# A change to a kernel

A Trainium2 kernel in raw Bass. Each change is traced through the code before it is run; then its result is given, and at the end why.

## The inputs

From the reference program:

~~~python
kernel_name = 'mk_gnn_preln_d2_gnn_r16_b1b9ad'
~~~

The reference program's inputs, by name, type and shape:

~~~text
x: float32 [6250, 160]
src: int32 [200000]
dst: int32 [200000]
edge_attr_16: float32 [200000, 16]
edge_attr_4: float32 [200000, 4]
node_vec1: float32 [6250, 1]
L0_gnn_gamma_s: float32 [64]
L0_gnn_beta_s: float32 [64]
L0_gnn_gamma_v: float32 [32]
L0_gnn_Ws_src: float32 [64, 64]
L0_gnn_Wv_src: float32 [32, 32]
L0_gnn_Ws_dst: float32 [64, 64]
L0_gnn_Wv_dst: float32 [32, 32]
L0_gnn_W_rbf: float32 [16, 224]
L0_gnn_W_alpha: float32 [96, 64]
L0_gnn_alpha_dot: float32 [1, 4, 16]
L0_gnn_Ws_val: float32 [96, 64]
L0_gnn_Wv_val: float32 [128, 32]
L0_gnn_Wg: float32 [64, 32]
L0_gnn_w2_ss: float32 [64]
L0_gnn_w2_sv: float32 [64]
L0_gnn_w2_vs: float32 [32]
L0_gnn_w2_vv0: float32 [32]
L0_gnn_w2_vv1: float32 [32]
L0_gnn_Ws_vlin: float32 [96, 64]
L0_gnn_Wv_vlin: float32 [128, 32]
L0_gnn_Wps: float32 [64, 64]
L0_gnn_Wpv: float32 [32, 32]
L1_gnn_Wfc1: float32 [16, 64]
L1_gnn_Wfc2: float32 [64, 192]
L1_gnn_Wsc0: float32 [64, 64]
L1_gnn_Wsc1: float32 [32, 32]
L1_gnn_Wl1_0: float32 [64, 64]
L1_gnn_Wl1_1: float32 [32, 32]
L1_gnn_Wl2_s: float32 [96, 64]
L1_gnn_Wl2_v: float32 [96, 32]
L1_gnn_Wa: float32 [96, 1]
~~~

## The kernel

This version passes the check below. Parts that the changes do not touch are left out, as marked.

~~~python
import math
from contextlib import ExitStack
import numpy as np
import concourse.bass as bass
from concourse import mybir
F32 = mybir.dt.float32
I32 = mybir.dt.int32
ALU = mybir.AluOpType
ACT = mybir.ActivationFunctionType
AX = mybir.AxisListType
P = 128
N_NODES, N_EDGES = 6250, 200000
CS, CV, NB, HEADS, AS, AV = 64, 32, 16, 4, 16, 8
D = CS + 3 * CV
TILES = 4
GE = TILES * P
NG = -(-N_EDGES // GE)
NG_PAD = 392
GROUP_ROWS = 98
NT = -(-N_NODES // P)
CH = 7
NCH = NT // CH
NODES_PAD = NT * P
STATE_ROWS = 50 * P
HW = 1 + AS + 3 * AV
SW = HEADS * (1 + HW)
QW = CS + 1 + 3 * CV + 1
LEAST = -1e30
EPS = 1e-5
R2, R3 = 1 / math.sqrt(2.0), 1 / math.sqrt(3.0)
MAX_W = 50 * NG_PAD
class Chain:
    def __init__(self, eng, sem, per_round):
        self.eng, self.sem, self.per, self.base, self.k = eng, sem, per_round, 0, 0
    def begin(self, round_):
        self.base, self.k = round_ * self.per, 0
    def end(self):
        assert self.k == self.per, self.k
    def step(self, instruction):
        self.k += 1
        instruction.then_inc(self.sem, 1)
        self.eng.wait_ge(self.sem, self.base + self.k)
def wait_apart(eng, sem, value, tick):
    eng.wait_ge(sem, value)
    eng.sem_inc(tick, 1)
def build(nc, ins, out):
    ctx = ExitStack()
    with ctx:
        ctx.enter_context(nc.allow_non_contiguous_dma(reason="small tables, once"))
        program(nc, ctx, ins, out)
def program(nc, ctx, A, out):
    def sb(name, shape, dt=F32):
        return ctx.enter_context(nc.sbuf_tensor(name, shape, dt))
    def sem(name):
        return ctx.enter_context(nc.semaphore(name))
    def dram(name, shape, dt=F32):
        return nc.dram_tensor(name, shape, dt, kind="Internal").ap()
    src_tab = dram("src_tab", (NODES_PAD, D))
    dst_tab = dram("dst_tab", (NODES_PAD, D))
    f_tab = dram("f_tab", (NODES_PAD, CS + D))
    state = dram("state", (STATE_ROWS, SW))
    sums = dram("sums", (STATE_ROWS, QW))
    group_dram = dram("group_dram", (2, NG_PAD))
    ident = sb("ident", [P, P])
    iota_row = sb("iota_row", [P, P])
    iota_col = sb("iota_col", [P, 1])
    least_bc = sb("least_bc", [P, NG_PAD])
    window_from = sb("window_from", [1, NG_PAD + 8], I32)
# ... lines 69 to 75 stand in the diff
    gam_s = sb("gam_s", [P, CS])
    bet_s = sb("bet_s", [P, CS])
    gam_v = sb("gam_v", [P, CV])
    w_n0s = sb("w_n0s", [64, 2 * CS])
    w_n0v = sb("w_n0v", [96, 6 * CV])
    w_n1s = sb("w_n1s", [64, 2 * CS])
    w_n1v = sb("w_n1v", [96, 6 * CV])
    w_out_a = sb("w_out_a", [P, D])
    w_out_b = sb("w_out_b", [CV, D])
    w_fc1 = sb("w_fc1", [NB, 64])
    w_f01 = sb("w_f01", [64, P])
    w_f3 = sb("w_f3", [64, 96])
    w_f2 = sb("w_f2", [64, 96])
    w_c1 = sb("w_c1", [P, 97])
    w_c2 = sb("w_c2", [96, 65])
    w_c3 = sb("w_c3", [96, 96])
    attr = sb("attr", [P, NT])
    psum = [ctx.enter_context(nc.psum_tensor(f"bank_pair_{i}", [P, 1024], F32)) for i in range(4)]
    def heads(ap):
        return ap.rearrange("p (h c) -> p h c", h=HEADS)
    with ExitStack() as sx:
        def tmp(name, shape, dt=F32):
            return sx.enter_context(nc.sbuf_tensor(name, shape, dt))
        s_zero, s_load, s_ident, s_scale, s_gate, s_gatec = (sem(n) for n in (
            "s_zero", "s_load", "s_ident", "s_scale", "s_gate", "s_gatec"))
        s_dst, s_ext, s_extw, s_row, s_sc, s_init, s_initd, s_meta = (sem(n) for n in (
            "s_dst", "s_ext", "s_extw", "s_row", "s_sc", "s_init", "s_initd", "s_meta"))
        val_t = tmp("val_t", [CS, CS + 3 * CV])
        wg = tmp("wg", [CS, CV])
        scale5 = tmp("scale5", [P, 5])
        fac5 = tmp("fac5", [P, 5])
        dst_g = tmp("dst_g", [GROUP_ROWS, NG_PAD // GROUP_ROWS, GE], I32)
        ext_i = tmp("ext_i", [GROUP_ROWS, 2, NG_PAD // GROUP_ROWS])
        row = tmp("row", [1, 2, NG_PAD])
        cnt_f = tmp("cnt_f", [1, NG_PAD])
        cnt_i = tmp("cnt_i", [1, NG_PAD], I32)
        scan_a = tmp("scan_a", [1, NG_PAD])
        scan_b = tmp("scan_b", [1, NG_PAD])
        init_state = tmp("init_state", [P, 10, SW])
        iota_i = tmp("iota_i", [P, P], I32)
        iota_ci = tmp("iota_ci", [P, 1], I32)
        n_load = [0]
        with nc.Block() as block:
            @block.sync
            def _(sp):
                sp.dma_start(dst_g[:], A["dst_rows"].rearrange("(c p) e -> p c e", p=GROUP_ROWS)).then_inc(s_dst, 16)
                sp.wait_ge(s_zero, 1)
                def put(to, frm):
                    sp.dma_start(to, frm).then_inc(s_load, 16)
                    n_load[0] += 16
                put(idx_all[:], A["idx"].rearrange("g p c -> p g c"))
                put(adot[:], A["alpha_dot"].partition_broadcast(P))
                put(gam_s[:], A["gamma_s"].partition_broadcast(P))
                put(bet_s[:], A["beta_s"].partition_broadcast(P))
                put(gam_v[:], A["gamma_v"].partition_broadcast(P))
                put(attr[:], A["node_attr"])
                Wr = A["W_rbf"]
# ... lines 133 to 148 stand in the diff
                put(w_msg[64:128, 0, 0:32], Wv[0:64, :])
                put(w_msg[0:64, 1, 32:64], Wv[0:64, :])
                put(w_msg[64:128, 1, 64:96], Wv[0:64, :])
                for j in range(3):
                    r = slice(32 * j, 32 * j + 32)
                    u, w = 32 * ((j + 2) % 3), 32 * ((j + 1) % 3)
                    put(w_msg[r, 2, 96:160], Ws[64:96, :])
                    put(w_msg[r, 2, 192:256], Wa[64:96, :])
                    put(w_msg[r, 3, r], Wv[64:96, :])
                    put(w_msg[r, 4, u:u + 32], Wv[96:128, :])
                    put(w_msg[r, 5, w:w + 32], Wv[96:128, :])
                put(val_t[:, 0:64], A["Ws_val_t"][:, 0:64])
                for j in range(3):
                    put(val_t[:, 64 + 32 * j:96 + 32 * j], A["Ws_val_t"][:, 64:96])
                put(wg[:], A["Wg"])
                for b, r, _, source, first, axis, vec, vfirst in value_pieces():
                    to = heads(w_val[r:r + 32, b, :])
                    frm = A[source][first:first + 32, :]
                    if axis is None:
                        put(to[:, :, 0:AS], frm.rearrange("p (h c) -> p h c", h=HEADS))
                    else:
                        put(to[:, :, AS + AV * axis:AS + AV * axis + AV], frm.rearrange("p (h c) -> p h c", h=HEADS))
                    put(scale5[r:r + 32, b:b + 1], A[vec][vfirst:vfirst + 32, :])
                put(w_n0s[:, 0:64], A["Ws_src"])
                put(w_n0s[:, 64:128], A["Ws_dst"])
                put(w_n1s[:, 0:64], A["Wl1_0"])
                put(w_n1s[:, 64:128], A["Wsc0"])
                for j in range(3):
                    r = slice(32 * j, 32 * j + 32)
                    q = slice(96 + 32 * j, 128 + 32 * j)
                    put(w_n0v[r, r], A["Wv_src"])
                    put(w_n0v[r, q], A["Wv_dst"])
                    put(w_n1v[r, r], A["Wl1_1"])
                    put(w_n1v[r, q], A["Wsc1"])
                for h in range(HEADS):
                    rows = [(40 * h, AS, A["Wps"][AS * h:AS * h + AS, :], 0)]
                    rows += [(40 * h + AS + AV * x, AV, A["Wpv"][AV * h:AV * h + AV, :], CS + CV * x) for x in range(3)]
                    for r, n, frm, c in rows:
                        cut = min(max(P - r, 0), n)
                        width = frm.shape[1]
                        if cut:
                            put(w_out_a[r:r + cut, c:c + width], frm[0:cut, :])
                        if cut < n:
                            put(w_out_b[r + cut - P:r + n - P, c:c + width], frm[cut:n, :])
                put(w_fc1[:], A["Wfc1"])
                put(w_f01[:], A["Wfc2"][:, 0:128])
                put(w_c1[0:64, 0:64], A["Wl2_s"][0:64, :])
                put(w_c1[0:64, 64:65], A["Wa"][0:64, :])
                put(w_c1[64:128, 65:97], A["Wl2_v"][0:64, :])
                for j in range(3):
                    r = slice(32 * j, 32 * j + 32)
                    put(w_f3[:, r], A["Wfc2"][:, 160:192])
                    put(w_f2[:, r], A["Wfc2"][:, 128:160])
                    put(w_c2[r, 0:64], A["Wl2_s"][64:96, :])
                    put(w_c2[r, 64:65], A["Wa"][64:96, :])
                    put(w_c3[r, r], A["Wl2_v"][64:96, :])
                sp.wait_ge(s_ext, 2)
                for k in range(2):
                    sp.dma_start(group_dram[k, :].rearrange("(c p) -> p c", p=GROUP_ROWS), ext_i[:, k, :]).then_inc(s_extw, 16)
                sp.wait_ge(s_extw, 32)
                sp.dma_start(row[:], group_dram.rearrange("k g -> (k g)").unsqueeze(0).rearrange("o (k g) -> o k g", k=2)).then_inc(s_row, 16)
                sp.dma_start(least_bc[:], group_dram[0, :].partition_broadcast(P)).then_inc(s_meta, 16)
                sp.wait_ge(s_init, 1)
                for i in range(5):
                    sp.dma_start(state[i * 10 * P:(i + 1) * 10 * P, :].rearrange("(a p) c -> p a c", p=P), init_state[:]).then_inc(s_initd, 16)
                    sp.dma_start(sums[i * 10 * P:(i + 1) * 10 * P, :].rearrange("(a p) c -> p a c", p=P), init_state[:, :, 4:4 + QW]).then_inc(s_initd, 16)
                sp.wait_ge(s_initd, 160)
                sp.wait_ge(s_meta, 16)
                sp.wait_ge(s_load, n_load[0])
            @block.gpsimd
            def _(pool):
# ... lines 220 to 233 left out
            def _(dve):
                for t in (w_edge, w_msg, w_val, w_n0v, w_n1v, w_out_a, w_out_b, w_c1, w_c3):
# ... lines 236 to 316 left out
        def tmp(name, shape, dt=F32):
            return sx.enter_context(nc.sbuf_tensor(name, shape, dt))
# ... lines 319 to 323 left out
        both = tmp("both", [P, 2, CH, D])
        stats = tmp("stats", [P, 3, CH])
        S = {n: sem("n0_" + n) for n in ("x", "var", "std", "node", "tr", "trc", "pj", "pjc", "ch", "tick", "out")}
# ... lines 327 to 367 left out
                    for k in range(3):
                        act.wait_ge(S["var"], it * 3 + k + 1)
                        nc.scalar.activation(stats[:, 1, :], stats[:, 1, :], ACT.Sqrt).then_inc(S["std"], 1)
                    project_act(act, it, both, S)
            @block.tensor
            def _(pe):
                with pe.Fori(0, NCH) as it:
                    project_pe(pe, it, node, w_n0s, w_n0v, S)
    layer0(nc, ctx, A, locals())
    node1(nc, ctx, A, locals())
    layer1(nc, ctx, A, locals())
    node2(nc, ctx, A, locals(), out)
def value_pieces():
    out = []
    for k in range(4):
        for j in range(3):
            r = 32 * j
            if k == 0:
                out.append((0, r, 1.0, "Wv_vlin", 64, j, "w2_vs", 0))
            elif j == k - 1:
                out.append((k, r, R3, "Ws_vlin", 64, None, "w2_vv0", 0))
            elif k - 1 == (j + 1) % 3:
                out.append((k, r, R2, "Wv_vlin", 96, (j + 2) % 3, "w2_vv1", 0))
            else:
                out.append((k, r, -R2, "Wv_vlin", 96, (j + 1) % 3, "w2_vv1", 0))
        for b, r, first in ((k, 96, 0), (4, 32 * k, 32)):
            if k == 0:
                out.append((b, r, 1.0, "Ws_vlin", first, None, "w2_ss", first))
            else:
                out.append((b, r, 1.0, "Wv_vlin", first, k - 1, "w2_sv", first))
    return out
def first_window(eng, window_from, g):
    at = slice(g, g + 1) if isinstance(g, int) else bass.ds(g, 1)
    return eng.value_load(window_from[0:1, at], min_val=0, max_val=MAX_W)
def more_windows(eng, first, end, body):
    with eng.If(first + 1 < end):
        with eng.Fori(first + 1, end) as w:
            body(w)
def schedule(step):
    def run(eng):
        step(0, 0, 0, True, False, False)
        step(1, 1, 0, True, True, False)
        with eng.Fori(1, NG // 2) as i:
            step(i * 2, 0, i, True, True, True)
            step(i * 2 + 1, 1, i, True, True, True)
        for g in range(NG // 2 * 2, NG):
            step(g, g % 2, g // 2, True, True, True)
        step(NG, NG % 2, NG // 2, False, True, True)
        step(NG + 1, (NG + 1) % 2, (NG + 1) // 2, False, False, True)
    return run
def mid_use(slot, use):
    return use if slot == 1 else use - 1
def group_of(ap, g):
    return ap[g] if isinstance(g, int) else ap[bass.ds(g, 1)].squeeze(0)
def layer0(nc, ctx, A, K):
    (ident, iota_row, iota_col, least_bc, window_from, idx_all, w_edge, w_msg, w_val, adot, psum, state,
     src_tab, dst_tab) = (K[n] for n in (
        "ident", "iota_row", "iota_col", "least_bc", "window_from", "idx_all", "w_edge", "w_msg", "w_val",
        "adot", "psum", "state", "src_tab", "dst_tab"))
    s = {n: ctx.enter_context(nc.semaphore("l0_" + n)) for n in (
        "edge0", "edge1", "wide0", "wide1", "got0", "got1", "summed", "scaled", "turned", "turned_copied",
        "logit_turned", "logit_copied", "value_turned", "weighted", "block_done", "message", "tanh", "relu",
        "gated", "gate", "logit", "logit_step", "value_block", "value", "top", "top_at_edge", "top_read", "far",
        "shifted", "expd", "value_scaled", "rescale", "factors", "window_sum", "merged", "win_step", "dst0", "dst1",
        "state_in", "state_out", "tick", "tick_v", "tick_s", "indexed", "scalars", "at_node", "first_masks",
        "dst_taken", "related", "more_at", "more_masks", "more_dst", "more_step")}
    heads = K["heads"]
    with ExitStack() as sx:
        def tmp(name, shape, dt=F32):
            return sx.enter_context(nc.sbuf_tensor(name, shape, dt))
        idx = [tmp(f"idx{i}", [P, 2 * TILES], I32) for i in range(2)]
# ... lines 439 to 447 stand in the diff
        sT2 = tmp("sT2", [P, GE])
        vT = tmp("vT", [96, GE])
        blocks = tmp("blocks", [P, 6, GE])
        th = tmp("th", [P, TILES, 96])
        rl = tmp("rl", [P, TILES, 64])
        lg = tmp("lg", [P, TILES, 64])
        gated = [tmp(f"gated{i}", [P, TILES, 256]) for i in range(2)]
        gates = tmp("gates", [P, TILES, CV])
        logits = [tmp(f"logits{i}", [P, TILES * HEADS]) for i in range(2)]
        logit_bc = [tmp(f"logit_bc{i}", [P, HEADS, GE]) for i in range(2)]
        vblocks = tmp("vblocks", [P, 5, GE])
        far = tmp("far", [P, GE])
        at_node = [tmp(f"at_node{i}", [P, GE]) for i in range(2)]
        to_node = [tmp(f"to_node{i}", [P, TILES, P]) for i in range(2)]
        M = {"at_node": at_node, "to_node": to_node, "iota_row": iota_row, "dst_more": tmp("dst_more", [P, GE], I32),
             "dst_f": tmp("dst_f", [P, TILES]),
             "rel": tmp("rel", [P, TILES]),
             "first_node": tmp("first_node", [P, 1]),
             "down": tmp("down", [P, 1])}
        junk = tmp("junk", [P, HEADS, GE], mybir.dt.bfloat16)
        top = tmp("top", [P, HEADS])
        shift = tmp("shift", [P, TILES * HEADS])
        vals = tmp("vals", [P, TILES * HEADS, HW])
        st_in = tmp("st_in", [P, SW])
        st_out = tmp("st_out", [P, SW])
        diff = tmp("diff", [P, 2 * HEADS])
        fac = tmp("fac", [P, 2 * HEADS])
        part = tmp("part", [P, 2, HEADS * HW])
        pT, pW, pM, pV = psum
        messages = pM[:].rearrange("p (t c) -> p t c", t=TILES)
        def value_tile(t):
            o = 512 * (t // 2) + D * (t % 2)
            return pV[:, o:o + D]
        win = pV[:, 320:320 + HEADS * HW]
        top_edge = pV[:, 512 + 320:512 + 320 + TILES * HEADS]
        ebank = lambda b: pW[:, 512 * (b % 2):512 * (b % 2) + 512]
        with nc.Block() as block:
# ... lines 485 to 494 stand in the diff
                    wait_apart(sp, s["more_at"], w, s["tick_s"])
                    sp.dma_start(M["dst_more"][:], group_of(A["dst_rows"], g).partition_broadcast(P)).then_inc(s["more_dst"], 16)
                def step(g, slot, use, now, mid, late):
                    if now:
                        if not mid:
                            load_edge(0, 0)
                            load_dst(0, 0)
                        else:
                            wait_apart(sp, s["scaled"], g, s["tick_s"])
                        load_edge(g + 1, 1 - slot)
                        if mid:
                            wait_apart(sp, s["at_node"], g, s["tick_s"])
                        load_dst(g + 1, 1 - slot)
                        if late:
                            wait_apart(sp, s["value_block"], g * 5 - 5, s["tick_s"])
                        y = group_of(A["y"], g)
                        sp.dma_start(y_all[slot][:], y.partition_broadcast(P)).then_inc(s[f"wide{slot}"], 16)
                        for k in range(4):
                            sp.dma_start(y_quad[slot][32 * k:32 * k + 32, :], y[k, :].partition_broadcast(32)).then_inc(s[f"wide{slot}"], 16)
                    window_rows(nc, sp, g, mid, late, window_from, K["least_i"], state, st_in, st_out, s,
                                load_more_dst)
                sp.sem_inc(s["state_out"], 16)
                schedule(step)(sp)
                total = sp.value_load(window_from[0:1, NG:NG + 1], min_val=1, max_val=MAX_W)
                wait_apart(sp, s["state_out"], total * 16 + 16, s["tick_s"])
                sp.wait_ge(s[f"dst{NG % 2}"], 16 * (NG // 2 + 1))
            @block.gpsimd
            def _(pool):
                def wait(sm, value):
                    wait_apart(pool, sm, value, s["tick"])
                def gather(g, slot, use, fresh):
                    if not fresh:
                        wait(s[f"got{slot}"], use * 128)
                    pool.tensor_copy(idx[slot][:], idx_all[:, bass.ds(g, 1), :].rearrange("p a c -> p (a c)")).then_inc(s["indexed"], 1)
                    wait(s["indexed"], g + 1)
                    if not fresh:
                        wait(s["summed"], g - 1)
                    for t in range(TILES):
                        for buf, table, c in ((got_src, src_tab, t), (got_dst, dst_tab, TILES + t)):
                            pool.indirect_dma_start(
                                out=buf[slot][:, t, :], out_offset=None, in_=table[:, :],
                                in_offset=bass.IndirectOffsetOnAxis(ap=idx[slot][:, c:c + 1], axis=0)
                            ).then_inc(s[f"got{slot}"], 16)
                def combine(g, slot, use, fresh):
                    wait(s[f"got{slot}"], use * 128 + 128)
                    if not fresh:
                        wait(s["turned"], g - 1)
                    twice = [P, TILES, 2, CS]
                    pool.tensor_tensor(msg[slot][:, :, 0:2 * CS].rearrange("p t (k c) -> p t k c", k=2),
                                       got_src[slot][:, :, 0:CS].unsqueeze(2).broadcast_to(twice),
# ... lines 545 to 551 stand in the diff
                def step(g, slot, use, now, mid, late):
                    if now:
                        gather(g + 1, 1 - slot, mid_use(slot, use) + 1 if mid else 0, not mid)
                    if late:
                        more_masks(pool, wait, g - 2, K, s, M, slot, A["dst_rows"])
                    if now:
                        wait(s[f"dst{slot}"], use * 16 + 16)
                        first_masks(pool, wait, g, K, s, M, slot, late, dst_bc[slot])
                        combine(g + 1, 1 - slot, mid_use(slot, use) + 1 if mid else 0, not mid)
                pool.sem_inc(s["window_sum"], 1)
                pool.sem_inc(s["more_step"], 1)
                gather(0, 0, 0, True)
                combine(0, 0, 0, True)
                schedule(step)(pool)
            @block.tensor
            def _(pe):
                def spread_logits(p, slot, h):
                    for t in range(TILES):
                        c = t * HEADS + h
                        last = nc.tensor.transpose(ebank(h)[:, P * t:P * t + P],
                                                   logits[slot][:, c:c + 1].broadcast_to([P, P]), ident[:])
                    last.then_inc(s["logit_turned"], 1)
                def top_to_edges(slot):
                    for t in range(TILES):
                        last = nc.tensor.matmul(top_edge[:, HEADS * t:HEADS * t + HEADS], at_node[slot][:, P * t:P * t + P],
                                                top[:], start=True, stop=True)
                    last.then_inc(s["top_at_edge"], 1)
                def sum_window(w, slot):
                    pe.wait_ge(s["merged"], w + 1)
                    pe.wait_ge(s["value_scaled"], w + 1)
                    for t in range(TILES):
                        last = nc.tensor.matmul(win, to_node[slot][:, t, :],
                                                vals[:, HEADS * t:HEADS * t + HEADS, :].rearrange("p h c -> p (h c)"),
                                                start=t == 0, stop=t == TILES - 1)
                    last.then_inc(s["window_sum"], 1)
                def step(g, slot, use, now, mid, late):
                    other = 1 - slot
                    if mid or late:
                        first = first_window(pe, window_from, g - 1)
                    if late:
                        late_first = first_window(pe, window_from, g - 2)
                    if now:
                        pe.wait_ge(s["summed"], g + 1)
                        for t in range(TILES):
                            c = slice(P * t, P * t + P)
                            nc.tensor.transpose(pT[:, c], msg[slot][:, t, 0:2 * CS], ident[:])
                            last = nc.tensor.transpose(pT[0:96, 512 + P * t:640 + P * t], msg[slot][:, t, 2 * CS:], ident[:])
                        last.then_inc(s["turned"], 1)
                    if mid:
                        pe.wait_ge(s["logit"], g)
                        spread_logits(g - 1, other, 0)
                        spread_logits(g - 1, other, 1)
                    if late:
                        sum_window(late_first, slot)
                        def more(w):
                            pe.wait_ge(s["more_masks"], w + 1)
                            pe.wait_ge(s["top"], w + 2)
                            top_to_edges(slot)
                            sum_window(w, slot)
                        more_windows(pe, late_first, first, more)
                    if mid:
                        pe.wait_ge(s["gated"], g)
                        pe.wait_ge(s["scalars"], g)
                        if now:
                            pe.wait_ge(s["turned_copied"], g + 1)
                        for t in range(TILES):
                            nc.tensor.transpose(pT[:, P * t:P * t + P], gated[other][:, t, 0:P], ident[:])
                            last = nc.tensor.transpose(pT[:, 512 + P * t:640 + P * t], gated[other][:, t, P:2 * P], ident[:])
                        last.then_inc(s["value_turned"], 1)
                        for h in (2, 3):
                            pe.wait_ge(s["logit_copied"], g * 4 - 4 + h - 1)
                            spread_logits(g - 1, other, h)
                    if now:
                        def weigh(b):
                            m = P if b < 2 else 96
                            if b == 0:
                                pe.wait_ge(s["scaled"], g + 1)
                            if b < 2 and mid:
# ... lines 630 to 636 stand in the diff
                            m = P if b < 2 else 96
                            return nc.tensor.matmul(messages[:, t, c0:c1], blocks[0:m, b, P * t:P * t + P],
# ... lines 639 to 650 stand in the diff
                        last.then_inc(s["message"], 1)
                    if mid:
                        pe.wait_ge(s["first_masks"], g)
                        pe.wait_ge(s["top"], first + 2)
                        top_to_edges(other)
                        pe.wait_ge(s["value_block"], g * 5)
                        for t in range(TILES):
                            if t == 2:
                                pe.wait_ge(s["top_read"], first + 1)
                            for b in range(5):
                                last = nc.tensor.matmul(value_tile(t), vblocks[:, b, P * t:P * t + P], w_val[:, b, :],
                                                        start=b == 0, stop=b == 4)
                        last.then_inc(s["value"], 1)
                schedule(step)(pe)
            @block.scalar
            def _(act):
                def make_far(w, slot):
                    act.wait_ge(s["top"], w + 1)
                    nc.scalar.activation(far[:], at_node[slot][:], ACT.Copy, scale=-LEAST, bias=LEAST).then_inc(s["far"], 1)
                def exponentials(w):
                    act.wait_ge(s["window_sum"], w + 1)
                    act.wait_ge(s["shifted"], w + 1)
                    nc.scalar.activation(vals[:, :, 0], shift[:], ACT.Exp).then_inc(s["expd"], 1)
                    act.wait_ge(s["rescale"], w + 1)
                    nc.scalar.activation(fac[:], diff[:], ACT.Exp).then_inc(s["factors"], 1)
                def step(g, slot, use, now, mid, late):
                    other = 1 - slot
                    if now:
                        act.wait_ge(s["turned"], g + 1)
                        if mid:
                            act.wait_ge(s["block_done"], g * 6)
                        nc.scalar.activation(sT2[:], pT[:, 0:512], ACT.Copy)
                        nc.scalar.activation(vT[:], pT[0:96, 512:1024], ACT.Copy).then_inc(s["turned_copied"], 1)
                    if mid:
                        for h in range(HEADS):
                            act.wait_ge(s["logit_turned"], g * 4 - 4 + h + 1)
                            nc.scalar.activation(logit_bc[other][:, h, :], ebank(h), ACT.Copy).then_inc(s["logit_copied"], 1)
                    if late:
                        first = first_window(act, window_from, g - 2)
                        end = first_window(act, window_from, g - 1)
                        def more(w):
                            act.wait_ge(s["more_at"], w + 1)
                            make_far(w, slot)
                            exponentials(w)
                        more_windows(act, first, end, more)
                    if mid:
                        first = first_window(act, window_from, g - 1)
                        act.wait_ge(s["at_node"], g)
                        make_far(first, other)
                    if now:
                        act.wait_ge(s["message"], g + 1)
                        nc.scalar.activation(th[:], messages[:, :, 96:192], ACT.Tanh, scale=0.5).then_inc(s["tanh"], 1)
                        nc.scalar.activation(rl[:], messages[:, :, 192:256], ACT.Relu, scale=0.8).then_inc(s["relu"], 1)
                        act.wait_ge(s["tanh"], g + 1)
                        nc.scalar.activation(gated[slot][:, :, 96:128], th[:, :, 0:32], ACT.Copy, bias=1.0)
                        nc.scalar.activation(gated[slot][:, :, 128:256].rearrange("p t (k c) -> p t k c", k=4),
                                             th[:, :, 32:64].unsqueeze(2).broadcast_to([P, TILES, 4, 32]),
                                             ACT.Copy, bias=1.0).then_inc(s["scalars"], 1)
                    if mid:
                        exponentials(first)
                schedule(step)(act)
            @block.vector
            def _(dve):
                def take_top(w, slot):
                    dve.wait_ge(s["far"], w + 1)
                    dve.sem_inc(s["tick_v"], 1)
                    for h in range(HEADS):
                        last = dve.tensor_tensor_reduce(out=junk[:, h, :], in0=logit_bc[slot][:, h, :], in1=far[:], scale=1.0,
                                                        scalar=LEAST, op0=ALU.add, op1=ALU.max, accum_out=top[:, h:h + 1])
                    last.then_inc(s["top"], 1)
# ... lines 721 to 745 left out
                def step(g, slot, use, now, mid, late):
                    other = 1 - slot
                    if late:
                        first = first_window(dve, window_from, g - 2)
                        end = first_window(dve, window_from, g - 1)
                        merge(first)
# ... lines 752 to 756 left out
                        more_windows(dve, first, end, more)
# ... lines 758 to 762 left out
                    if mid:
                        dve.wait_ge(s[f"wide{other}"], mid_use(slot, use) * 80 + 80)
# ... lines 765 to 769 left out
                    if now:
                        for b in range(6):
# ... lines 772 to 777 left out
                            dve.tensor_tensor(blocks[0:m, b, :], ebank(b)[0:m, :], (sT2 if b < 2 else vT)[0:m, :],
                                              ALU.mult).then_inc(s["block_done"], 1)
                    if mid:
                        first = first_window(dve, window_from, g - 1)
                        dve.wait_ge(s["logit_copied"], g * 4)
                        dve.sem_inc(s["tick_v"], 1)
                        take_top(first, other)
                        shift_logits(first, other)
# ... lines 786 to 800 left out
                    if mid:
                        dve.wait_ge(s["value"], g)
                        scale_values(first)
# ... lines 804 to 806 left out
def window_rows(nc, sp, g, mid, late, window_from, least_i, table, st_in, st_out, s, load_more_dst=None):
    def row_of(q, steps):
        at = slice(q, q + 1) if isinstance(q, int) else bass.ds(q, 1)
# ... lines 810 to 817 left out
    if late:
        first = first_window(sp, window_from, g - 2)
        end = first_window(sp, window_from, g - 1)
        store(first, row_of(g - 2, 0))
        if load_more_dst is not None:
            sp.sem_inc(s["more_dst"], 16)
        def more(w):
            row = row_of(g - 2, w - first)
# ... lines 826 to 829 left out
        more_windows(sp, first, end, more)
    if mid:
        load(first_window(sp, window_from, g - 1), row_of(g - 1, 0))
def relate(pool, wait, g, K, s, M):
    at = slice(g, g + 1) if isinstance(g, int) else bass.ds(g, 1)
# ... lines 835 to 843 left out
def first_masks(pool, wait, g, K, s, M, slot, late, dst_bc):
    at = slice(g, g + 1) if isinstance(g, int) else bass.ds(g, 1)
    if late:
        wait(s["window_sum"], first_window(pool, K["window_from"], g - 1) + 1)
    pool.tensor_copy(M["dst_f"][:], K["idx_all"][:, at, TILES:2 * TILES].rearrange("p a c -> p (a c)")).then_inc(s["dst_taken"], 1)
    wait(s["dst_taken"], g + 1)
    relate(pool, wait, g, K, s, M)
    wait(s["related"], g + 1)
    masks(pool, M, slot, dst_bc, s.get("at_node"), s["first_masks"])
    wait(s["first_masks"], g + 1)
def more_masks(pool, wait, g, K, s, M, slot, dst_rows):
    at = slice(g, g + 1) if isinstance(g, int) else bass.ds(g, 1)
    first = first_window(pool, K["window_from"], g)
    end = first_window(pool, K["window_from"], g + 1)
    def more(w):
        wait(s["window_sum"], w + 1)
        if dst_rows is not None:
            wait(s["more_dst"], w * 16 + 16)
        pool.tensor_copy(M["dst_f"][:], K["idx_all"][:, at, TILES:2 * TILES].rearrange("p a c -> p (a c)")).then_inc(s["more_step"], 1)
        wait(s["more_step"], w * 4 + 2)
# ... lines 864 to 866 left out
        wait(s["more_step"], w * 4 + 3)
        pool.tensor_tensor(M["rel"][:], M["rel"][:], M["down"][:].broadcast_to([P, TILES]), ALU.subtract)
        pool.tensor_tensor(M["first_node"][:], M["first_node"][:], M["down"][:], ALU.add).then_inc(s["more_step"], 1)
        wait(s["more_step"], w * 4 + 4)
        masks(pool, M, slot, None if dst_rows is None else M["dst_more"], s.get("more_at"), s["more_masks"])
        pool.tensor_scalar(M["down"][:], M["down"][:], float(P), None, ALU.add).then_inc(s["more_step"], 1)
        wait(s["more_step"], w * 4 + 5)
        wait(s["more_masks"], w + 1)
    wait(s["more_step"], first * 4 + 1)
# ... lines 876 to 879 left out
    with pool.If(first + 1 < end):
        with pool.Fori(first + 1, end) as w:
            more(w)
def node1(nc, ctx, A, K):
    keep, ident, psum, state, attr = (K[n] for n in ("keep", "ident", "psum", "state", "attr"))
    chunk_rows, normalize, project_pe, project_act = (K[n] for n in ("chunk_rows", "normalize", "project_pe", "project_act"))
    with ExitStack() as sx:
        def tmp(name, shape, dt=F32):
            return sx.enter_context(nc.sbuf_tensor(name, shape, dt))
# ... lines 889 to 898 left out
        both = tmp("both1", [P, 2, CH, D])
        f_out = tmp("f_out", [P, CH, CS + D])
        stats = tmp("stats1", [P, 3, CH])
        S = {n: ctx.enter_context(nc.semaphore("n1_" + n)) for n in (
            "x", "var", "std", "node", "tr", "trc", "pj", "pjc", "ch", "tick", "out", "agg", "at", "atc", "res", "resc", "f")}
        S["nts"] = tmp("nts1", [64, CH * P])
        S["ntv"] = tmp("ntv1", [96, CH * P])
        with nc.Block() as block:
# ... lines 907 to 962 left out
            def _(pe):
                with pe.Fori(0, NCH) as it:
                    pe.wait_ge(S["agg"], it + 1)
                    for t in range(CH):
                        c = slice(t * P, (t + 1) * P)
# ... lines 968 to 971 left out
                    for t in range(CH):
                        c = slice(t * P, (t + 1) * P)
# ... lines 974 to 979 left out
def layer1(nc, ctx, A, K):
# ... lines 981 to 986 left out
    with ExitStack() as sx:
        def tmp(name, shape, dt=F32):
            return sx.enter_context(nc.sbuf_tensor(name, shape, dt))
        idx = [tmp(f"idx1{i}", [P, TILES], I32) for i in range(2)]
        got = [tmp(f"gotf{i}", [P, TILES, CS + D]) for i in range(2)]
        rbf = [tmp(f"rbf{i}", [NB, GE]) for i in range(2)]
        y_scal = [tmp(f"y_scal{i}", [P, GE]) for i in range(2)]
        y_vec = [tmp(f"y_vec{i}", [96, GE]) for i in range(2)]
        y_edge = [tmp(f"y_edge{i}", [P, TILES, 4]) for i in range(2)]
        th = tmp("th1", [64, GE])
        hid = [tmp(f"hid{i}", [64, GE]) for i in range(2)]
        e0T = [tmp(f"e0T{i}", [P, GE]) for i in range(2)]
        e1T = [tmp(f"e1T{i}", [96, GE]) for i in range(2)]
        prod = tmp("prod", [P, 3, GE])
# ... lines 1001 to 1013 left out
        with nc.Block() as block:
            @block.sync
            def _(sp):
                def load_rbf(g, slot):
                    sp.dma_start(rbf[slot][:], group_of(A["rbf"], g)).then_inc(s[f"edge{slot}"], 16)
                def step(g, slot, use, now, mid, late):
                    if now:
# ... lines 1021 to 1027 left out
                        e, y = s[f"wide{slot}"], group_of(A["y"], g)
                        sp.dma_start(y_scal[slot][0:64, :], y[0, :].partition_broadcast(64)).then_inc(e, 16)
                        for x in range(3):
                            sp.dma_start(y_vec[slot][32 * x:32 * x + 32, :], y[x + 1, :].partition_broadcast(32)).then_inc(e, 16)
                        sp.dma_start(y_edge[slot][:], group_of(A["y_edge"], g)).then_inc(e, 16)
# ... lines 1033 to 1037 left out
                sp.wait_ge(s[f"edge{NG % 2}"], 16 * (NG // 2 + 1))
            @block.gpsimd
            def _(pool):
                def wait(sm, value):
                    wait_apart(pool, sm, value, s["tick"])
                def gather(g, slot, use, fresh):
                    if not fresh:
                        wait(s[f"got{slot}"], use * 64)
                    pool.tensor_copy(idx[slot][:], idx_all[:, bass.ds(g, 1), 0:TILES].rearrange("p a c -> p (a c)")).then_inc(s["indexed"], 1)
                    wait(s["indexed"], g + 1)
                    if not fresh:
                        wait(s["turned"], g - 1)
# ... lines 1050 to 1054 left out
                def step(g, slot, use, now, mid, late):
                    if now:
                        gather(g + 1, 1 - slot, mid_use(slot, use) + 1 if mid else 0, not mid)
                    if late:
                        more_masks(pool, wait, g - 2, K, s, M, slot, None)
                    if mid:
                        first_masks(pool, wait, g - 1, K, s, M, 1 - slot, late, None)
# ... lines 1062 to 1067 left out
            def _(pe):
# ... lines 1069 to 1074 left out
                def step(g, slot, use, now, mid, late):
                    other = 1 - slot
                    if late:
                        first = first_window(pe, window_from, g - 2)
# ... lines 1079 to 1082 left out
                    if now:
                        pe.wait_ge(s[f"edge{slot}"], use * 16 + 16)
                        nc.tensor.matmul(raw, K["w_fc1"][:], rbf[slot][:], start=True, stop=True).then_inc(s["hidden_raw"], 1)
                        pe.wait_ge(s[f"got{slot}"], use * 64 + 64)
# ... lines 1087 to 1096 left out
                    if late:
                        pe.wait_ge(s["first_masks"], g - 1)
                        pe.wait_ge(s["edge_value"], g - 1)
                        sum_window(first, slot)
# ... lines 1101 to 1103 left out
                        more_windows(pe, first, end, more)
                    if mid:
                        pe.wait_ge(s["product"], g * 3)
                        pe.wait_ge(s["scaled_product"], g * 2)
                        for t in range(TILES):
                            c = slice(P * t, P * t + P)
# ... lines 1110 to 1115 left out
            def _(act):
                def step(g, slot, use, now, mid, late):
# ... lines 1118 to 1132 left out
            def _(dve):
# ... lines 1134 to 1137 left out
                def step(g, slot, use, now, mid, late):
# ... lines 1139 to 1146 left out
                    if mid:
                        dve.wait_ge(s["weight"], g * 3 - 1)
                        dve.tensor_tensor(prod[0:96, 1, :], pW[0:96, 0:512], e1T[other][:], ALU.mult).then_inc(s["product"], 1)
                        dve.wait_ge(s[f"wide{other}"], mid_use(slot, use) * 80 + 80)
# ... lines 1151 to 1156 left out
                    if late:
                        first = first_window(dve, window_from, g - 2)
                        end = first_window(dve, window_from, g - 1)
                        merge(first)
                        more_windows(dve, first, end, merge)
# ... lines 1162 to 1183 left out
        def tmp(name, shape, dt=F32):
            return sx.enter_context(nc.sbuf_tensor(name, shape, dt))
        S = {n: ctx.enter_context(nc.semaphore("n2_" + n)) for n in ("x0", "x1", "ch", "res", "out0", "out1")}
# ... lines 1187 to 1230 left out
def kernel(**inputs):
# ... lines 1232 to 1234 left out
    pad_e = NG_PAD * GE - N_EDGES
# ... lines 1236 to 1238 left out
    arrays = {
# ... lines 1240 to 1242 left out
        "dst_rows": dst.reshape(NG_PAD, GE),
        "rbf": np.pad(a["edge_attr_16"], ((0, pad_e), (0, 0))).reshape(NG_PAD, GE, NB).transpose(0, 2, 1),
        "y": y.reshape(NG_PAD, GE, 4).transpose(0, 2, 1),
# ... lines 1246 to 1262 left out
~~~

## The check

Each version is built for the chip and then run in the instruction-level simulator with its race detector on. The run must end, and the outputs must be finite and agree with the reference within bounds. A version can fail by a data race, a semaphore race, a deadlock, NaN or inf, wrong values, a read of memory that it has not written, or a refusal by the build. The simulator fills memory that was never written with NaN and refuses most reads of bytes that still belong to an earlier tile. The race detector takes semaphore waits and drains, with what follows from them, as order. Queue order serves between TensorE's matmuls and transposes, except in the row-tile case below; on another engine it does not order a compute instruction's write after an earlier compute instruction's read, whatever the distance. It also counts as data races, when nothing orders them, two engines on one PSUM bank and 32-partition quadrant, reads included; two matmuls from different row tiles of one tiling mode into one bank and quadrant; and two Pool instructions in which different Q7 cores both read or both write the same 16 partitions, the cores being counted from each operand's start partition. A wait on an engine's compute instruction covers its earlier compute instructions. Most reads of SBUF or PSUM bytes last written under another tensor's name are refused, padding included.

## Change 1, to the kernel above

~~~diff
--- before.py
+++ after.py
@@ -69,7 +69,7 @@
     least_i = sb("least_i", [1, NG_PAD], I32)
     idx_all = sb("idx_all", [P, NG_PAD, 2 * TILES], I32)
     keep = sb("keep", [P, NT, D])
-    w_edge = sb("w_edge", [64, 6, P])
+    w_edge = sb("w_edge", [P, 3, P])
     w_msg = sb("w_msg", [P, 6, 256])
     w_val = sb("w_val", [P, 5, D])
     adot = sb("adot", [P, HEADS * AS])
@@ -133,16 +133,19 @@
                 o_ss, o_sv, o_vs, o_vv0, o_vv1 = 0, CS, 2 * CS, 2 * CS + CV, 2 * CS + 2 * CV
                 def edge_rows(k):
                     return slice(NB * k, NB * k + NB)
-                put(w_edge[edge_rows(0), 0, 0:64], Wr[:, o_ss:o_ss + 64])
-                put(w_edge[edge_rows(1), 0, 64:128], Wr[:, o_sv:o_sv + 64])
-                put(w_edge[edge_rows(2), 1, 0:64], Wr[:, o_sv:o_sv + 64])
-                put(w_edge[edge_rows(3), 1, 64:128], Wr[:, o_sv:o_sv + 64])
+                def edge_block(b):
+                    return lambda k: (slice(64 * (b % 2) + NB * k, 64 * (b % 2) + NB * k + NB), b // 2)
+                first, second = edge_block(0), edge_block(1)
+                put(w_edge[first(0) + (slice(0, 64),)], Wr[:, o_ss:o_ss + 64])
+                put(w_edge[first(1) + (slice(64, 128),)], Wr[:, o_sv:o_sv + 64])
+                put(w_edge[second(2) + (slice(0, 64),)], Wr[:, o_sv:o_sv + 64])
+                put(w_edge[second(3) + (slice(64, 128),)], Wr[:, o_sv:o_sv + 64])
                 for j in range(3):
-                    c = slice(32 * j, 32 * j + 32)
-                    put(w_edge[edge_rows(j + 1), 2, c], Wr[:, o_vv0:o_vv0 + 32])
-                    put(w_edge[edge_rows(0), 3, c], Wr[:, o_vs:o_vs + 32])
-                    put(w_edge[edge_rows((j + 1) % 3 + 1), 4, c], Wr[:, o_vv1:o_vv1 + 32])
-                    put(w_edge[edge_rows((j + 2) % 3 + 1), 5, c], Wr[:, o_vv1:o_vv1 + 32])
+                    c = (slice(32 * j, 32 * j + 32),)
+                    put(w_edge[edge_block(2)(j + 1) + c], Wr[:, o_vv0:o_vv0 + 32])
+                    put(w_edge[edge_block(3)(0) + c], Wr[:, o_vs:o_vs + 32])
+                    put(w_edge[edge_block(4)((j + 1) % 3 + 1) + c], Wr[:, o_vv1:o_vv1 + 32])
+                    put(w_edge[edge_block(5)((j + 2) % 3 + 1) + c], Wr[:, o_vv1:o_vv1 + 32])
                 Wa, Ws, Wv = A["W_alpha"], A["Ws_val"], A["Wv_val"]
                 put(w_msg[0:64, 0, 96:160], Ws[0:64, :])
                 put(w_msg[0:64, 0, 192:256], Wa[0:64, :])
@@ -439,9 +442,9 @@
         got_src = [tmp(f"got_src{i}", [P, TILES, D]) for i in range(2)]
         got_dst = [tmp(f"got_dst{i}", [P, TILES, D]) for i in range(2)]
         msg = [tmp(f"msg{i}", [P, TILES, CS + D]) for i in range(2)]
-        rbf4 = [tmp(f"rbf4{i}", [64, GE]) for i in range(2)]
-        y16 = [tmp(f"y16{i}", [64, GE]) for i in range(2)]
-        edge = [tmp(f"edge{i}", [64, GE]) for i in range(2)]
+        rbf4 = [tmp(f"rbf4{i}", [P, GE]) for i in range(2)]
+        y16 = [tmp(f"y16{i}", [P, GE]) for i in range(2)]
+        edge = [tmp(f"edge{i}", [P, GE]) for i in range(2)]
         y_all = [tmp(f"y_all{i}", [P, 4, GE]) for i in range(2)]
         y_quad = [tmp(f"y_quad{i}", [P, GE]) for i in range(2)]
         dst_bc = [tmp(f"dst_bc{i}", [P, GE], I32) for i in range(2)]
@@ -485,10 +488,10 @@
             @block.sync
             def _(sp):
                 def load_edge(g, slot):
-                    for k in range(4):
+                    for k in range(8):
                         rows = slice(NB * k, NB * k + NB)
                         sp.dma_start(rbf4[slot][rows, :], group_of(A["rbf"], g)).then_inc(s[f"edge{slot}"], 16)
-                        sp.dma_start(y16[slot][rows, :], group_of(A["y"], g)[k, :].partition_broadcast(NB)).then_inc(s[f"edge{slot}"], 16)
+                        sp.dma_start(y16[slot][rows, :], group_of(A["y"], g)[k % 4, :].partition_broadcast(NB)).then_inc(s[f"edge{slot}"], 16)
                 def load_dst(g, slot):
                     sp.dma_start(dst_bc[slot][:], group_of(A["dst_rows"], g).partition_broadcast(P)).then_inc(s[f"dst{slot}"], 16)
                 def load_more_dst(g, w):
@@ -545,7 +548,7 @@
                                        got_dst[slot][:, :, 0:CS].unsqueeze(2).broadcast_to(twice), ALU.add)
                     pool.tensor_tensor(msg[slot][:, :, 2 * CS:], got_src[slot][:, :, CS:D], got_dst[slot][:, :, CS:D],
                                        ALU.add).then_inc(s["summed"], 1)
-                    wait(s[f"edge{slot}"], use * 128 + 128)
+                    wait(s[f"edge{slot}"], use * 256 + 256)
                     if not fresh:
                         wait(s["weighted"], g * 6 - 6)
                     pool.tensor_tensor(edge[slot][:], rbf4[slot][:], y16[slot][:], ALU.mult).then_inc(s["scaled"], 1)
@@ -630,7 +633,8 @@
                                 pe.wait_ge(s["logit_copied"], g * 4 - 1 + b)
                             if b >= 2:
                                 pe.wait_ge(s["block_done"], g * 6 + b - 1)
-                            nc.tensor.matmul(ebank(b)[0:m, :], w_edge[:, b, 0:m], edge[slot][:], start=True,
+                            r = slice(64 * (b % 2), 64 * (b % 2) + 64)
+                            nc.tensor.matmul(ebank(b)[0:m, :], w_edge[r, b // 2, 0:m], edge[slot][r, :], start=True,
                                              stop=True).then_inc(s["weighted"], 1)
                         def add_block(t, b):
                             c0, c1 = ((0, 256), (32, 96), (96, 256), (0, 96), (0, 96), (0, 96))[b]
@@ -639,12 +643,14 @@
                                                     w_msg[0:m, b, c0:c1], start=b == 0, stop=b == 5)
                         weigh(0)
                         weigh(1)
-                        for b in range(6):
+                        for b in range(0, 6, 2):
                             if b < 4:
+                                weigh(b + 3)
                                 weigh(b + 2)
-                            pe.wait_ge(s["block_done"], g * 6 + b + 1)
+                            pe.wait_ge(s["block_done"], g * 6 + b + 2)
                             for t in (0, 2):
                                 add_block(t, b)
+                                add_block(t, b + 1)
                         for t in (1, 3):
                             for b in range(6):
                                 last = add_block(t, b)
~~~

### Trace

1. The hunks in order, without judgement.
 - `w_edge` goes from `[64, 6, P]` to `[P, 3, P]`.
 - The `put`s into `w_edge` use `edge_block(b)`: partitions `64*(b%2)+16k`, middle index `b//2`.
 - `rbf4`, `y16`, `edge` grow from 64 to 128 partitions, two slots each.
 - `load_edge` runs 8 trips instead of 4, with `y` row `k % 4`; semaphores `edge0`, `edge1`.
 - `combine` waits for `use * 256 + 256` instead of `use * 128 + 128`.
 - `weigh(b)` takes rows `64*(b%2)` onward of `w_edge` and `edge`, index `b // 2`; its output stays `ebank(b)`; semaphore `weighted`.
 - The PE loop steps by two: `weigh(b + 3)`, then `weigh(b + 2)`, then one wait on `block_done` for two blocks, then `add_block` for both.

2. Weight layout. For b=1, k=2, `second(2)` gives partitions 64+32=96 to 112, index 0. For b=4, j=0, `edge_block(4)(2)` gives partitions 32 to 48, index 2. For b=5, j=0, k=3: partitions 112 to 128, index 2. The largest index is 5//2=2, inside 3. Blocks b and b+1 of one pair share an index but lie in different halves, so no `put` overwrites another. `w_edge` is in the list `for t in (w_edge, w_msg, ...)` on the vector engine; the body of that loop is left out, and the list still names the whole tensor. `n_load` counts each `put`, so the final `s_load` wait adapts.

3. Edge rows. With k=0..7, rows 16k to 16k+16 cover 0 to 128 of both tensors. Partition 64+16k holds `y[k]`, because (k+4)%4=k, which matches the weight halves. Each group adds 8*2*16=256 to `edge{slot}`. At use 0 the wait is 256, at use 1 it is 512, and at use 195 it is 50176; each is exactly the full count of that load. Could the next load into the slot mix into that count? `load_edge(g + 1, ...)` follows `wait_apart(sp, s["scaled"], g, ...)`: group g-1, the previous user of that slot, has then been multiplied, and its own wait consumed the whole earlier count. No ceiling for a semaphore value is asserted here.

4. Pool multiplication. `edge[slot][:]`, `rbf4[slot][:]` and `y16[slot][:]` are all 128-partition SBUF operands starting at 0, and every partition is written by the DMAs. The guard for overwriting `edge[slot]` is `wait(s["weighted"], g * 6 - 6)`. For group g=2 this is 6, all six weigh matmuls of group 0; the total per group is still six. The reordering inside a group does not disturb this guard.

5. PE operand legality. `w_edge[r, b // 2, 0:m]` and `edge[slot][r, :]` both start at partition 0 or 64, with K=64, and the output is 512 fp32, one bank. Can two row tiles meet in one bank? `ebank(b)` uses `b % 2`, and the row half is also `b % 2`: bank 0 of `pW` is always the lower tile and bank 1 always the upper one. The matmuls of one bank thus share a row tile. The logit transposes into these banks are fenced by `logit_copied` before `weigh(0)` and `weigh(1)`.

6. Message accumulation. For b=0 the PE waits for `block_done` g*6+2, then runs blocks 0 and 1 for t=0 and t=2. These lie in different banks of `pM`: t=0 in the first, t=2 in the second. `start=b == 0` falls on each tile's first matmul over columns 0 to 256, and t=1 and t=3 start only after t=0 and t=2 have all six blocks. One open group per bank remains, so the zero-region rule stated by the Trainium skill's PSUM page is respected. The last pair waits for g*6+6, covering every block used by t=1 and t=3.

7. Progress. For g=0: `weigh(0)`, `weigh(1)` bring `weighted` to 2. `weigh(3)` waits for `block_done` 2, which blocks 0 and 1 can supply. Then `weigh(2)` waits for 1, already met. `weigh(5)` waits for 4, needing blocks 2 and 3, whose matmuls have both been issued. No cycle appears.

8. Count against identity of `weighted`. Issue order is now 0, 1, 3, 2, 5, 4, and each adds 1. After `weigh(3)`, `weighted` is g*6+3; after `weigh(2)` it is g*6+4. The vector engine is unchanged: `for b in range(6):` consumes blocks in order 0, 1, 2, ..., reading `ebank(b)[0:m, :]`. Its waits sit in left-out lines 772 to 777. In the old order the value that announced block b was g*6+b+1. Question: does the value for block 2, g*6+3, still announce bank 0? It does not: it is now delivered by `weigh(3)`, which filled bank 1.

9. Following that. With the count g*6+3 the vector engine may start block 2 and read bank 0, partitions 0 to 96, while `weigh(2)` writes that bank. `weigh(2)` waits only for `block_done` g*6+1, and `weigh(3)` before it for g*6+2; both are counts of blocks 0 and 1 and say nothing of block 2's read. Nothing printed orders the read against the write. The same recurs for block 4: g*6+5 comes from `weigh(5)`, and `weigh(4)` writes bank 0 afterwards. Blocks 3 and 5 stay covered, since their counts come after both matmuls of the pair. Only a wait in the left-out lines that asked for a whole pair would close this; no printed line shows one.

10. Severity. The Trainium skill says that a TensorE write and a VectorE read of one bank and quadrant at once is a collision, and the race detector counts it on order alone. A stale product of `weigh(0)` could also enter `blocks[:, 2, :]`, but that value error would come behind the race. It would arise at the first group, g=0.

11. Weighing. Layout, counts, tiles, accumulation and progress all close. The swapped pair breaks the tie between the nth increment of `weighted` and block n, and an unordered PE write and vector read of `pW` bank 0 is the expected first failure. The residual doubt is the exact constant in the unseen vector wait.

Verdict before the run: it fails with a data race (chance of passing: 13 in 100).

### Result

The version failed with a data race.

~~~text
PsumBankConflict: PSUM bank conflict (core 0): DVE READ(bank_pair_1) and the earlier PE WRITE(bank_pair_1) both use PSUM bank 2, partitions 0-31, and nothing orders them: the earlier instruction is PE instruction #210 and engine DVE is only synchronized with PE instructions through #209.
Prior Instruction I-2417 :  PE Matmult wait:S[l0_block_done]>=1 out=[dt.float32@bank_pair_1_set:[[1024, 96], [1, 512]]] in=[dt.float32@edge0_set:[[512, 64], [1, 512]], dt.float32@w_edge_set+128:[[384, 64], [1, 96]]] start_tensor_calc=True stop_tensor_calc=True tile_size=(64, 128) tile_position=(0, 0)  update:S[l0_weighted]++1
Current Instruction I-3745 : DVE TensorTensor wait:S[l0_weighted]>=3 out=[dt.float32@blocks_set+1024:[[3072, 96], [1, 512]]] in=[dt.float32@bank_pair_1_set:[[1024, 96], [1, 512]], dt.float32@vT_set:[[512, 96], [1, 512]]] op=AluOpType.mult  update:S[l0_block_done]++1
~~~

## Trying a fix

Steps 8 and 9 found this. DVE #I-3745 waits for `l0_weighted` 3, which `weigh(3)` supplies, while I-2417, PE #210, is `weigh(2)` writing `bank_pair_1` bank 2, its first bank. Issuing `weigh(b + 2)` first restores count order there, and for blocks 4 and 5.

~~~diff
--- before.py
+++ after.py
@@ -646,6 +646,6 @@
                         for b in range(0, 6, 2):
                             if b < 4:
+                                weigh(b + 2)
                                 weigh(b + 3)
-                                weigh(b + 2)
                             pe.wait_ge(s["block_done"], g * 6 + b + 2)
                             for t in (0, 2):
~~~

Blocks are issued 0 to 5, so count g*6+b+1 of `weighted` again belongs to block b. `weigh(2)` needs `block_done` g*6+1 and `weigh(3)` g*6+2, both supplied by blocks already issued, so no deadlock follows. Banks, row halves and the 64-row packing stay. The remaining risk is a fault hidden so far, such as the larger `edge` totals, up to 50176, or a left-out wait. Chance of passing: 86 in 100.

The patched version passed the check.

The patched version passes the check, which confirms that ascending issue order is enough; it was not run on a chip. The patch cures the fault. It gives up the pairwise start: `weigh(b + 2)` no longer comes behind the wait for `block_done` g*6+b+2, which `weigh(b + 3)` keeps, so the two row halves may start apart. The row packing and the loop by pairs remain.

## Why change 1 failed

A counting semaphore says how many producers have finished, not which. Before the change `weigh` was issued in ascending order, so each count came from the block it announced. By the Trainium skill's PSUM page, a TensorE write and a VectorE read of one bank and quadrant at once raise `PSUM_COLLISION`, and readers mostly get wrong data. A chip would likely be harmed (not run).

The trace in hindsight. The forecast was right, and by the real cause. Steps 8 and 9 decided it, and both hold.

Step 8 rested on the left-out vector wait, inferred from the old pairing of count and block. The message settles it, as step 9 computed for group 0, and the doubt about a wait for the whole pair is closed. The recurrence at block 4 was not reached by the failing run; it rests on the same pairing, since the vector wait for that block stands on a left-out line. The patched version has neither case, since even blocks are issued first there.

To carry over. When matmuls that share one counting semaphore are reordered, recount which of them supplies each value the consumer waits for. Check that this matmul, or one issued before it, is the one that wrote what the consumer then reads. Blocks 3 and 5 were safe in change 1 in the second way: their counts came from `weigh(2)` and `weigh(4)`, which filled the other bank but were issued after `weigh(3)` and `weigh(5)`.
